# A change to a kernel

A Trainium2 kernel in Tile. Each change is traced through the code before it is run; then its result is given, and at the end why.

## The inputs

From the reference program:

~~~python
kernel_name = 'mk_macaron_d1_jaxref_r8_7cb82f'
~~~

The reference program's inputs, by name, type and shape:

~~~text
L0_attn_x: float32 [1, 2048, 128]
L0_attn_norm1_g: float32 [128]
L0_attn_norm1_b: float32 [128]
L0_attn_qkv_w: float32 [384, 128]
L0_attn_proj_w: float32 [128, 128]
L0_attn_proj_b: float32 [128]
L0_attn_norm2_g: float32 [128]
L0_attn_norm2_b: float32 [128]
L0_attn_fc1_w: float32 [512, 128]
L0_attn_fc1_b: float32 [512]
L0_attn_fc2_w: float32 [128, 512]
L0_attn_fc2_b: float32 [128]
L0_ffn_Wqkv: float32 [6, 128, 3072]
L0_ffn_q_scale: float32 [6, 64]
L0_ffn_k_scale: float32 [6, 64]
L0_ffn_Wo: float32 [6, 1024, 128]
L0_ffn_ln_g: float32 [6, 128]
L0_ffn_ln_b: float32 [6, 128]
L0_ffn_W1: float32 [6, 128, 682]
L0_ffn_b1: float32 [6, 682]
L0_ffn_W2: float32 [6, 341, 128]
L0_ffn_b2: float32 [6, 128]
~~~

## The kernel

This version passes the check below.

~~~python
from contextlib import ExitStack
import concourse.bass as bass
import concourse.tile as tile
from concourse import mybir
from concourse._compat import with_exitstack
F32 = mybir.dt.float32
BF16 = mybir.dt.bfloat16
AF = mybir.ActivationFunctionType
ALU = mybir.AluOpType
AX = mybir.AxisListType
PSUM = bass.MemoryType.PSUM
P = 128
N = 2048
DEPTH = 6
HEADS = 16
DH = 64
INNER = HEADS * DH
WIN = 32
CH = 512
NCH = N // CH
AC = 256
NAC = N // AC
SQ = 64
SK = SQ + WIN
STEPS = 4
DI = 341
LASTI = DI - 2 * P
HID = 512
LN_EPS = 1e-5
@with_exitstack
def kernel_body(ctx: ExitStack, tc: tile.TileContext, a: dict, out: bass.AP):
    nc = tc.nc
    const = ctx.enter_context(tc.tile_pool(name="const", bufs=1))
    xo = const.tile([P, N], F32, name="xo")
    for c in range(NCH):
        nc.sync.dma_start(xo[:, c * CH : (c + 1) * CH], a["xT"][:, c * CH : (c + 1) * CH])
    rot = const.tile([P, 2, 3, AC], F32, name="rot")
    nc.sync.dma_start(rot.rearrange("p s r t -> p (s r t)"), a["rot"])
    qks = const.tile([P, DEPTH, 2, 2], F32, name="qks")
    nc.sync.dma_start(qks.rearrange("p l s h -> p (l s h)"), a["qks"])
    band = const.tile([P, 2, SK], BF16, name="band")
    nc.sync.dma_start(band, a["band"])
    ident_b = const.tile([P, P], BF16, name="ident_b")
    nc.sync.dma_start(ident_b, a["ident_b"])
    sq_consts = const.tile([P, 4, P], F32, name="sq_consts")
    nc.sync.dma_start(sq_consts, a["squares"])
    ident, hmask, sel_r, rot_m = (sq_consts[:, i, :] for i in range(4))
    sel = const.tile([P, 5, 32], F32, name="sel")
    nc.sync.dma_start(sel, a["sel"])
    lvec = const.tile([P, DEPTH, 9], F32, name="lvec")
    nc.sync.dma_start(lvec, a["lvec"])
    avec = const.tile([P, 10], F32, name="avec")
    nc.sync.dma_start(avec, a["avec"])
    mean_w = const.tile([P, P], F32, name="mean_w")
    nc.vector.memset(mean_w, 1.0 / P)
    eps_ln = const.tile([P, 1], F32, name="eps_ln")
    nc.vector.memset(eps_ln, LN_EPS)
    xa = const.tile([P, N + 1], F32, name="xa")
    xf = const.tile([P, N + 1], F32, name="xf")
    for t in (xa, xf):
        nc.gpsimd.memset(t[:, 0:1], 0.0)
    rnk = [const.tile([P, 2, P], F32, name=f"rnk{i}") for i in range(2)]
    for t in rnk:
        nc.gpsimd.memset(t, 0.0)
    def halves(t0, n):
        return ((slice(0, 64), slice(t0, t0 + n)), (slice(64, P), slice(t0 + 1, t0 + n + 1)))
    def mean_var(pool, ps, src, xc, nm):
        mean_ps = ps(f"mean_{nm}")
        nc.tensor.matmul(mean_ps, mean_w, src, start=True, stop=True)
        nc.vector.tensor_tensor(xc, src, mean_ps, ALU.subtract)
        sq = pool.tile([P, CH], F32, tag="lnsq", name=f"lnsq_{nm}", bufs=1)
        nc.scalar.activation(sq, xc, AF.Square)
        return sq
    def variances(sq, var):
        for j in range(4):
            nc.tensor.matmul(
                var[:, j : j + 1], sq[:, j * P : (j + 1) * P], mean_w[:, 0:1],
                start=True, stop=True,
            )
    def broadcast(ps, rstd, nm):
        rb = ps(f"rb_{nm}")
        for j in range(4):
            nc.tensor.matmul(
                rb[:, j * P : (j + 1) * P],
                rstd[:, j : j + 1].to_broadcast([P, P]),
                ident,
                start=True,
                stop=True,
            )
        return rb
    def layernorm(pool, ps, src, name, put):
        xc = pool.tile([P, N], F32, tag="xc", name=f"xc_{name}", bufs=1)
        var_ps = ps(f"var_{name}")
        for c in range(NCH):
            sq = mean_var(pool, ps, src(c), xc[:, c * CH : (c + 1) * CH], f"{name}_{c}")
            variances(sq, var_ps[:, 4 * c : 4 * c + 4])
        rstd = pool.tile([P, 4 * NCH], F32, tag="rstd", name=f"rstd_{name}", bufs=2)
        nc.scalar.activation(rstd, var_ps[:, 0 : 4 * NCH], AF.Sqrt, bias=eps_ln)
        nc.vector.reciprocal(rstd, rstd)
        for c in range(NCH):
            rb = broadcast(ps, rstd[:, 4 * c : 4 * c + 4], f"{name}_{c}")
            put(c, xc[:, c * CH : (c + 1) * CH], rb)
    def ffn_module(m, last):
        with ExitStack() as st:
            wp = st.enter_context(tc.tile_pool(name=f"w{m}", bufs=1))
            def load_qk(l, g):
                w = wp.tile([P, 4, P], F32, tag=f"wqk{g}", name=f"wqk{g}_{m}_{l}")
                nc.sync.dma_start(w, a["Wqk"][l].rearrange("p (g f) -> p g f", g=4)[:, g, :]
                                  .rearrange("p (u f) -> p u f", u=4))
                return w
            def load_v(l, j):
                w = wp.tile([P, CH], F32, tag=f"wv{j}", name=f"wv{j}_{m}_{l}")
                nc.sync.dma_start(w, a["Wv"][l, :, j * CH : (j + 1) * CH])
                return w
            def load_o(l):
                w = wp.tile([P, 8, P], F32, tag="wo", name=f"wo_{m}_{l}")
                nc.sync.dma_start(w, a["Wo"][l].rearrange("(c p) f -> p c f", p=P))
                return w
            def load_ffn(l):
                w1 = wp.tile([P, 2, DI], F32, tag="w1", name=f"w1_{m}_{l}")
                w2 = wp.tile([P, 3, P], F32, tag="w2", name=f"w2_{m}_{l}")
                nc.sync.dma_start(w1, a["W1"][l].rearrange("p (s f) -> p s f", s=2))
                nc.sync.dma_start(
                    w2[:, 0:2, :], a["W2"][l, 0 : 2 * P, :].rearrange("(c p) f -> p c f", p=P)
                )
                nc.sync.dma_start(w2[0:LASTI, 2, :], a["W2"][l, 2 * P : DI, :])
                return w1, w2
            wqk = [load_qk(0, g) for g in range(4)]
            wv = [load_v(0, j) for j in range(2)]
            wo = load_o(0)
            wf = load_ffn(0)
            with ExitStack() as ln:
                lp = ln.enter_context(tc.tile_pool(name=f"ln{m}", bufs=2))
                lps = ln.enter_context(tc.tile_pool(name=f"lps{m}", bufs=4, space=PSUM))
                def put(c, xc, rb):
                    for rows, cols in halves(c * CH, CH):
                        nc.vector.tensor_tensor(xa[rows, cols], xc[rows], rb[rows], ALU.mult)
                layernorm(
                    lp,
                    lambda nm: lps.tile([P, CH], F32, tag="s", name=nm),
                    lambda c: xo[:, c * CH : (c + 1) * CH],
                    f"o{m}",
                    put,
                )
            work = st.enter_context(tc.tile_pool(name=f"work{m}", bufs=2))
            ps_sim = st.enter_context(tc.tile_pool(name=f"ps_sim{m}", bufs=3, space=PSUM))
            ps_small = st.enter_context(tc.tile_pool(name=f"ps_small{m}", bufs=4, space=PSUM))
            ps_ss = st.enter_context(tc.tile_pool(name=f"ps_ss{m}", bufs=1, space=PSUM))
            def small(name):
                return ps_small.tile([P, CH], F32, tag="small", name=name)
            tabs = {}
            def tables(l, s):
                t = work.tile([P, 4, AC], F32, tag="tab", name=f"tab{s}_{m}_{l}", bufs=3)
                for i, (r, half) in enumerate(((0, 0), (1, 0), (2, 1), (0, 1))):
                    nc.gpsimd.tensor_scalar(
                        t[:, i, :], rot[:, s, r, :], qks[:, l, s, half : half + 1], None, ALU.mult
                    )
                tabs[l, s] = t
            chunks = {}
            def chunk(l, c):
                if (l, c) not in chunks:
                    chunks[l, c] = {"nm": f"{m}_{l}_{c}"}
                return chunks[l, c]
            def project(l, c, g, s):
                d = chunk(l, c)
                nm = f"{d['nm']}_{g}"
                if g == 0 and s == 0:
                    d["q"] = work.tile([P, 2, 4, AC], F32, tag="abq", name=f"abq_{nm}", bufs=1)
                if g % 2 == 0 and s == 1:
                    d["k", g // 2] = work.tile(
                        [P, 2, 2, AC], F32, tag="abk", name=f"abk_{nm}", bufs=3
                    )
                xs = xa[:, c * AC : (c + 1) * AC]
                ps = small(f"p{s}_{nm}")
                ps3 = ps.rearrange("p (u t) -> p u t", u=2)
                for u in range(2):
                    nc.tensor.matmul(
                        ps3[:, u, :], wqk[g][:, 2 * s + u, :], xs, start=True, stop=True
                    )
                prod = work.tile([P, 2, 2, AC], F32, tag="prod", name=f"prod{s}_{nm}", bufs=2)
                nc.vector.tensor_tensor(
                    prod,
                    ps3.unsqueeze(2).to_broadcast([P, 2, 2, AC]),
                    tabs[l, s].rearrange("p (u v) t -> p u v t", u=2),
                    ALU.mult,
                )
                sq = work.tile([P, 2, AC], F32, tag="sq", name=f"sq{s}_{nm}", bufs=4)
                nc.scalar.activation(sq, ps3, AF.Square)
                d["sq", g, s] = sq
                to = d["q"][:, :, g, :] if s == 0 else d["k", g // 2][:, :, g % 2, :]
                nc.gpsimd.tensor_tensor(to, prod[:, 0], prod[:, 1], ALU.add)
                if c == NAC - 1 and s == 1 and l + 1 < DEPTH:
                    wqk[g] = load_qk(l + 1, g)
            def square_sums(l, c, g):
                d = chunk(l, c)
                if g == 0:
                    d["ss"] = ps_ss.tile([P, CH], F32, tag="ss", name=f"ss_{d['nm']}")
                for u in range(4):
                    nc.tensor.matmul(
                        d["ss"][32 * u : 32 * u + 32, 0:AC],
                        sel[:, g, :],
                        d["sq", g, u // 2][:, u % 2, :],
                        start=(g == 0), stop=(g == 3),
                    )
            def values_proj(l, c, i):
                d = chunk(l, c)
                t, j = divmod(i, 2)
                ti = 2 * c + t
                nm = f"{d['nm']}_{i}"
                if j == 0:
                    d["v", t] = work.tile([P, INNER], F32, tag="v", name=f"v_{nm}", bufs=2)
                v = d["v", t]
                ps = small(f"pv_{nm}")
                nc.tensor.matmul(ps, xa[:, ti * P : (ti + 1) * P], wv[j], start=True, stop=True)
                nc.scalar.copy(v[:, j * CH : (j + 1) * CH], ps)
                if c == NAC - 1 and t == 1 and l + 1 < DEPTH:
                    wv[j] = load_v(l + 1, j)
            def values_windows(l, c, t):
                d = chunk(l, c)
                ti = 2 * c + t
                nm = f"{d['nm']}_{t}"
                v = d["v", t]
                ve = work.tile([SK, INNER], F32, tag="ve", name=f"ve_{nm}", bufs=2)
                vo = work.tile([SK, INNER], F32, tag="vo", name=f"vo_{nm}", bufs=2)
                if ti == 0:
                    nc.gpsimd.memset(ve[0:WIN, :], 0.0)
                else:
                    vp = d["v", 0] if t else chunks[l, c - 1]["v", 1]
                    nc.sync.dma_start(ve[0:WIN, :], vp[96:P, :])
                nc.sync.dma_start(ve[WIN:SK, :], v[0:64, :])
                nc.sync.dma_start(vo, v[WIN:P, :])
                d["vs", t] = (ve, vo)
            def gather_q(l, c):
                d = chunk(l, c)
                h = work.tile([P, 8, AC], F32, tag="hq", name=f"hq_{d['nm']}")
                d["hq"] = h
                for j in range(4):
                    for u in range(2):
                        r = 64 * (j % 2) + 32 * u
                        nc.sync.dma_start(
                            h[r : r + 32, j // 2 :: 2, :], d["q"][32 * j : 32 * j + 32, u]
                        )
            def gather_k(l, c, g2):
                d = chunk(l, c)
                if g2 == 0:
                    d["hk"] = work.tile([P, 8, WIN + AC], F32, tag="hk", name=f"hk_{d['nm']}")
                for j in range(4):
                    for u in range(2):
                        r = 64 * (j % 2) + 32 * u
                        first = 4 * g2 + j // 2
                        nc.sync.dma_start(
                            d["hk"][r : r + 32, first : first + 3 : 2, WIN:],
                            d["k", g2][32 * j : 32 * j + 32, u],
                        )
            def norms_a(l, c):
                d = chunk(l, c)
                nm = d["nm"]
                ss = work.tile([P, AC], F32, tag="ss", name=f"sss_{nm}", bufs=1)
                nc.vector.tensor_copy(ss, d["ss"][:, 0:AC])
                d["sss"] = ss
            def norms_b(l, c):
                d = chunk(l, c)
                nm, ss = d["nm"], d["sss"]
                nt = small(f"nt_{nm}")
                for t in range(2):
                    nc.tensor.matmul(
                        nt[:, 32 * t : 32 * t + 32], ss[:, t * P : (t + 1) * P], sel[:, 4, :],
                        start=True, stop=True,
                    )
                n = work.tile([P, 2, 2, HEADS], F32, tag="n", name=f"n_{nm}", bufs=1)
                nc.vector.tensor_scalar(
                    n.rearrange("p t s h -> p (t s h)"), nt[:, 0:64], 1e-24, None, ALU.max
                )
                d["n"] = n
            def norms_c(l, c):
                d = chunk(l, c)
                nm, n = d["nm"], d["n"]
                nc.scalar.activation(n, n, AF.Sqrt)
                rq = work.tile([P, 2, HEADS], F32, tag="rq", name=f"rq_{nm}", bufs=2)
                nc.vector.reciprocal(rq, n[:, :, 0, :])
                d["rq"] = rq
                rk = rnk[c % 2]
                nc.vector.reciprocal(
                    rk.rearrange("p t (g r) -> p t g r", g=4)[:, :, :, 0:4],
                    n[:, :, 1, :].rearrange("p t (g j) -> p t g j", g=4),
                )
            def spread_norms(l, c):
                d = chunk(l, c)
                nm = d["nm"]
                rt = small(f"rt_{nm}")
                for t in range(2):
                    nc.tensor.transpose(rt[:, t * P : (t + 1) * P], rnk[c % 2][:, t, :], ident)
                rts = work.tile([P, AC], F32, tag="rts", name=f"rts_{nm}", bufs=1)
                nc.vector.tensor_copy(rts, rt[:, 0:AC])
                d["rts"] = rts
            def scale_keys(l, c, g2):
                d = chunk(l, c)
                nm, rts = d["nm"], d["rts"]
                rs = [small(f"r_{nm}_{2 * g2 + i}") for i in range(2)]
                for i in range(2):
                    rows = slice(32 * (2 * g2 + i), 32 * (2 * g2 + i) + 32)
                    nc.tensor.matmul(
                        rs[i][:, 0:AC], sel_r[rows, :], rts[rows, :], start=True, stop=True
                    )
                for i in range(2):
                    k = d["k", g2][:, :, i, :]
                    nc.vector.tensor_tensor(
                        k, k, rs[i][:, 0:AC].unsqueeze(1).to_broadcast([P, 2, AC]), ALU.mult
                    )
                gather_k(l, c, g2)
            def earlier_keys(l, c):
                d = chunk(l, c)
                first = d["hk"][:, :, 0:WIN]
                if c == 0:
                    nc.gpsimd.memset(first, 0.0)
                    return
                ps = small(f"pk_{d['nm']}")
                ps3 = ps[:, 0 : 8 * WIN].rearrange("p (h t) -> p h t", h=8)
                nc.tensor.matmul(
                    ps3, rot_m, chunks[l, c - 1]["hk"][:, :, AC:], start=True, stop=True
                )
                nc.scalar.copy(first, ps3)
            def similarities(l, c, step):
                d = chunk(l, c)
                t, h8 = divmod(step, 2)
                nm = f"{d['nm']}_{step}"
                mask = band[:, 0 if 2 * c + t == 0 else 1, :].unsqueeze(1).to_broadcast([P, 4, SK])
                sims = [ps_sim.tile([P, CH], F32, tag="sim", name=f"sim_{nm}_{p}") for p in range(2)]
                sims = [s[:, 0 : 4 * SK].rearrange("p (i k) -> p i k", k=SK) for s in sims]
                for par in range(2):
                    nc.tensor.matmul(
                        sims[par], ident_b, mask, start=True, stop=False, skip_group_check=True
                    )
                for i in range(4):
                    for s in range(2):
                        for par in range(2):
                            rows = slice(64 * par, 64 * par + 64)
                            at = t * P + SQ * s
                            nc.tensor.matmul(
                                sims[par][SQ * s : SQ * s + SQ, i, :],
                                d["hq"][rows, 4 * h8 + i, at : at + SQ],
                                d["hk"][rows, 4 * h8 + i, at : at + SK],
                                start=False, stop=True, skip_group_check=True,
                            )
                d["sims", step] = sims
                st8 = work.tile([P, 2, 2, 4], F32, tag="st8", name=f"st8_{nm}", bufs=3)
                d["st8", step] = st8
                rq = d["rq"][:, t, 8 * h8 : 8 * h8 + 8].rearrange("p (i r) -> p r i", r=2)
                for par in range(2):
                    nc.vector.tensor_reduce(
                        st8[:, 0, par, :], sims[par], AX.X, ALU.max, negate=True
                    )
                    nc.vector.tensor_tensor(
                        st8[:, 0, par, :], st8[:, 0, par, :], rq[:, par, :], ALU.mult
                    )
            def exponentials(l, c, step, par):
                d = chunk(l, c)
                t, h8 = divmod(step, 2)
                if par == 0:
                    d["e", step] = work.tile(
                        [P, 2, 4, SK], F32, tag="e", name=f"e_{d['nm']}_{step}", bufs=3
                    )
                e, st8 = d["e", step], d["st8", step]
                rq = d["rq"][:, t, 8 * h8 : 8 * h8 + 8].rearrange("p (i r) -> p r i", r=2)
                for i in range(4):
                    nc.scalar.activation(
                        e[:, par, i, :], d["sims", step][par][:, i, :], AF.Exp,
                        bias=st8[:, 0, par, i : i + 1],
                        scale=rq[:, par, i : i + 1],
                        accum_out=st8[:, 1, par, i : i + 1],
                    )
            def normalised(l, c, step):
                d = chunk(l, c)
                st8 = d["st8", step]
                nc.vector.reciprocal(st8[:, 1], st8[:, 1])
                ef = d["e", step].rearrange("p r i k -> p (r i) k")
                nc.gpsimd.tensor_tensor(
                    ef, ef,
                    st8[:, 1].rearrange("p r i -> p (r i)").unsqueeze(2).to_broadcast([P, 8, SK]),
                    ALU.mult,
                )
            def transposed(l, c, step, par):
                d = chunk(l, c)
                nm = f"{d['nm']}_{step}"
                if par == 0:
                    d["eT", step] = work.tile([SK, 8, P], F32, tag="eT", name=f"eT_{nm}")
                te = small(f"te_{nm}_{par}")
                te3 = te.rearrange("p (i q) -> p i q", q=P)
                for i in range(4):
                    nc.tensor.transpose(te3[0:SK, i, :], d["e", step][:, par, i, :], ident)
                nc.vector.tensor_copy(d["eT", step][:, 4 * par : 4 * par + 4, :], te3[0:SK])
            def values(l, c, step):
                d = chunk(l, c)
                t, h8 = divmod(step, 2)
                nm = f"{d['nm']}_{step}"
                if h8 == 0:
                    d["oT", t] = work.tile([P, 8, P], F32, tag="oT", name=f"oT_{nm}", bufs=3)
                av = small(f"av_{nm}")
                av3 = av.rearrange("p (i q) -> p i q", q=P)
                for i in range(4):
                    for s in range(2):
                        for par in range(2):
                            h = 8 * h8 + 2 * i + par
                            nc.tensor.matmul(
                                av3[64 * par : 64 * par + 64, i, SQ * s : SQ * s + SQ],
                                d["vs", t][s][:, h * DH : (h + 1) * DH],
                                d["eT", step][:, 4 * par + i, SQ * s : SQ * s + SQ],
                                start=True, stop=True,
                            )
                nc.scalar.copy(d["oT", t][:, 4 * h8 : 4 * h8 + 4, :], av3)
            def output(l, c, t):
                nonlocal wo
                d = chunk(l, c)
                y = small(f"y_{d['nm']}_{t}")
                for i in range(8):
                    nc.tensor.matmul(
                        y[:, 0:P], wo[:, i, :], d["oT", t][:, i, :], start=(i == 0), stop=(i == 7)
                    )
                for rows, cols in halves(c * AC + t * P, P):
                    nc.vector.tensor_tensor(xf[rows, cols], y[rows, 0:P], xa[rows, cols], ALU.add)
                if t == 1 and c == NAC - 1 and l + 1 < DEPTH:
                    wo = load_o(l + 1)
            def feed_forward(l, f):
                nonlocal wf
                nm = f"{m}_{l}_{f}"
                t0 = f * CH
                xc = work.tile([P, CH], F32, tag="xc", name=f"xc_{nm}", bufs=1)
                sq = mean_var(work, small, xf[:, t0 : t0 + CH], xc, nm)
                yield
                var = small(f"var_{nm}")
                variances(sq, var)
                yield
                rstd = work.tile([P, 4], F32, tag="rstd", name=f"rstd_{nm}", bufs=2)
                nc.scalar.activation(rstd, var[:, 0:4], AF.Sqrt, bias=eps_ln)
                nc.vector.reciprocal(rstd, rstd)
                yield
                rb = broadcast(small, rstd, nm)
                nc.vector.tensor_tensor(xc, xc, rb, ALU.mult)
                nc.gpsimd.tensor_scalar(
                    xc, xc, lvec[:, l, 0:1], lvec[:, l, 1:2], ALU.mult, ALU.add
                )
                yield
                w1, w2 = wf
                h = work.tile([P, 3, CH], F32, tag="h", name=f"h_{nm}", bufs=1)
                for j in range(3):
                    r = P if j < 2 else LASTI
                    ps = [small(f"pf_{nm}_{j}_{s}") for s in range(2)]
                    for s in (1, 0):
                        nc.tensor.matmul(
                            ps[s][:r], w1[:, s, j * P : j * P + r], xc, start=True, stop=True
                        )
                    gate = work.tile([P, CH], F32, tag="gate", name=f"gate_{nm}_{j}", bufs=1)
                    nc.scalar.activation(
                        gate[:r], ps[1][:r], AF.Gelu, bias=lvec[:r, l, 6 + j : 7 + j]
                    )
                    nc.vector.scalar_tensor_tensor(
                        h[:r, j, :], ps[0][:r], lvec[:r, l, 3 + j : 4 + j], gate[:r],
                        ALU.add, ALU.mult,
                    )
                    yield
                y = small(f"yf_{nm}")
                for j in range(3):
                    r = P if j < 2 else LASTI
                    nc.tensor.matmul(
                        y, w2[:r, j, :], h[:r, j, :], start=(j == 0), stop=(j == 2)
                    )
                for rows, cols in halves(t0, CH):
                    nc.vector.scalar_tensor_tensor(
                        xa[rows, cols], y[rows], lvec[rows, l, 2:3], xf[rows, cols],
                        ALU.add, ALU.add,
                    )
                if l + 1 == DEPTH:
                    at = slice(t0, t0 + CH)
                    for rows, cols in halves(t0, CH):
                        nc.vector.scalar_tensor_tensor(
                            xo[rows, at], xa[rows, cols], 0.5, xo[rows, at], ALU.mult, ALU.add
                        )
                    if last:
                        nc.sync.dma_start(out[:, at], xo[:, at])
                elif f == NCH - 1:
                    wf = load_ffn(l + 1)
            plan = {}
            def at(step, pos, fn, *args):
                plan.setdefault(step, []).append((pos, len(plan[step]) if step in plan else 0, fn, args))
            def more(gen):
                next(gen, None)
            per = STEPS * NAC
            for l in range(DEPTH):
                for c in range(NAC):
                    t0 = per * l + STEPS * c
                    if c == 0:
                        at(t0 - 10, 46, tables, l, 0)
                        at(t0 - 8, 46, tables, l, 1)
                    for g in range(4):
                        for s in range(2):
                            at(t0 - 7 + g, 20 + 2 * s, project, l, c, g, s)
                        at(t0 - 7 + g, 70, square_sums, l, c, g)
                        at(t0 - 3 + g, 50, values_proj, l, c, g)
                    for t in range(2):
                        at(t0 - 2 + 2 * t, 62, values_windows, l, c, t)
                    at(t0 - 3, 1, gather_q, l, c)
                    at(t0 - 3, 2, norms_a, l, c)
                    at(t0 - 3, 24, norms_b, l, c)
                    at(t0 - 2, 5, norms_c, l, c)
                    at(t0 - 2, 26, spread_norms, l, c)
                    at(t0 - 2, 52, scale_keys, l, c, 0)
                    at(t0 - 2, 58, scale_keys, l, c, 1)
                    at(t0 - 1, 56, earlier_keys, l, c)
                    for s in range(STEPS):
                        at(t0 + s, 10, similarities, l, c, s)
                        at(t0 + s, 12, exponentials, l, c, s, 0)
                        at(t0 + s, 25, exponentials, l, c, s, 1)
                        at(t0 + s, 45, normalised, l, c, s)
                        at(t0 + s + 1, 40, transposed, l, c, s, 0)
                        at(t0 + s + 1, 41, transposed, l, c, s, 1)
                        at(t0 + s + 1, 60, values, l, c, s)
                    for t in range(2):
                        at(t0 + 3 + 2 * t, 55, output, l, c, t)
                for f in range(NCH):
                    gen = feed_forward(l, f)
                    t0 = per * l + 8 * f
                    for step, pos in (
                        (10, 57), (11, 57), (11, 66), (12, 57),
                        (14, 57), (16, 57), (18, 57), (20, 57),
                    ):
                        at(t0 + step, pos, more, gen)
            with tc.manual_schedule():
                for step in sorted(plan):
                    for _, _, fn, args in sorted(plan[step], key=lambda it: it[:2]):
                        fn(*args)
    def linear_module():
        with ExitStack() as st:
            wp = st.enter_context(tc.tile_pool(name="wl", bufs=1))
            work = st.enter_context(tc.tile_pool(name="workl", bufs=2))
            ps_small = st.enter_context(tc.tile_pool(name="ps_l", bufs=7, space=PSUM))
            ps_kv = st.enter_context(tc.tile_pool(name="ps_kv", bufs=1, space=PSUM))
            x = xa
            def small(name):
                return ps_small.tile([P, CH], F32, tag="small", name=name)
            wqkv = wp.tile([P, 3 * P], F32, name="wl_qkv")
            nc.sync.dma_start(wqkv, a["qkv_wT"])
            wproj = wp.tile([P, P], F32, name="wl_proj")
            nc.sync.dma_start(wproj, a["proj_wT"])
            wf1 = wp.tile([P, HID], F32, name="wl_fc1")
            nc.sync.dma_start(wf1, a["fc1_wT"])
            wf2 = wp.tile([P, HID // P, P], F32, name="wl_fc2")
            nc.sync.dma_start(wf2, a["fc2_wT"].rearrange("(c p) f -> p c f", p=P))
            qT = wp.tile([P, N], F32, name="wl_qT")
            def elu1(dst, src, n, nm):
                lo = work.tile([P, CH], F32, tag="lo", name=f"lo_{nm}")
                lo = lo[:, 0:n]
                nc.vector.tensor_scalar(lo, src, 0.0, None, ALU.min)
                nc.scalar.activation(lo, lo, AF.Exp)
                nc.vector.scalar_tensor_tensor(dst, src, 0.0, lo, ALU.max, ALU.add)
            def put0(c, xc, rb):
                nc.vector.tensor_tensor(x[:, c * CH : (c + 1) * CH], xc, rb, ALU.mult)
            layernorm(work, small, lambda c: xo[:, c * CH : (c + 1) * CH], "ol", put0)
            kv_ps = ps_kv.tile([P, CH], F32, tag="kv", name="kv_ps")
            def put1(c, xc, rb):
                hn = work.tile([P, CH], F32, tag="hn", name=f"hn1_{c}")
                nc.vector.tensor_tensor(hn, xc, rb, ALU.mult)
                nc.gpsimd.tensor_scalar(hn, hn, avec[:, 0:1], avec[:, 1:2], ALU.mult, ALU.add)
                ps = small(f"plq_{c}")
                nc.tensor.matmul(ps, wqkv[:, 0:P], hn, start=True, stop=True)
                elu1(qT[:, c * CH : (c + 1) * CH], ps, CH, f"q{c}")
                for j in range(4):
                    ps = small(f"plkv_{c}_{j}")
                    nc.tensor.matmul(
                        ps[:, 0 : 2 * P], hn[:, j * P : (j + 1) * P], wqkv[:, P : 3 * P],
                        start=True, stop=True,
                    )
                    k = work.tile([P, P], F32, tag="lk", name=f"lk_{c}_{j}")
                    elu1(k, ps[:, 0:P], P, f"k{c}_{j}")
                    v = work.tile([P, P + 1], F32, tag="lv", name=f"lv_{c}_{j}")
                    nc.gpsimd.memset(v[:, P : P + 1], 1.0)
                    nc.scalar.copy(v[:, 0:P], ps[:, P : 2 * P])
                    first, final = c == 0 and j == 0, c == NCH - 1 and j == 3
                    nc.tensor.matmul(kv_ps[:, 0 : P + 1], k, v, start=first, stop=final)
            layernorm(work, small, lambda c: x[:, c * CH : (c + 1) * CH], "l1", put1)
            kv = wp.tile([P, P], F32, name="wl_kv")
            nc.vector.tensor_tensor(kv, kv_ps[:, 0:P], hmask, ALU.mult)
            ksum = wp.tile([P, 1], F32, name="wl_ksum")
            nc.vector.tensor_copy(ksum, kv_ps[:, P : P + 1])
            km = wp.tile([P, P], F32, name="wl_km")
            nc.vector.tensor_scalar(km, hmask, ksum, None, ALU.mult)
            for c in range(NCH):
                cols = slice(c * CH, (c + 1) * CH)
                num, den = small(f"pln_{c}"), small(f"pld_{c}")
                nc.tensor.matmul(num, kv, qT[:, cols], start=True, stop=True)
                nc.tensor.matmul(den, km, qT[:, cols], start=True, stop=True)
                z = work.tile([P, CH], F32, tag="z", name=f"z_{c}")
                nc.vector.tensor_scalar(z, den, 1e-6, None, ALU.add)
                nc.vector.reciprocal(z, z)
                nc.vector.tensor_tensor(z, num, z, ALU.mult)
                y = small(f"ply_{c}")
                nc.tensor.matmul(y, wproj, z, start=True, stop=True)
                nc.vector.scalar_tensor_tensor(
                    x[:, cols], y, avec[:, 2:3], x[:, cols], ALU.add, ALU.add
                )
            def put2(c, xc, rb):
                cols = slice(c * CH, (c + 1) * CH)
                hn = work.tile([P, CH], F32, tag="hn", name=f"hn2_{c}")
                nc.vector.tensor_tensor(hn, xc, rb, ALU.mult)
                nc.gpsimd.tensor_scalar(hn, hn, avec[:, 3:4], avec[:, 4:5], ALU.mult, ALU.add)
                h = work.tile([P, HID // P, CH], F32, tag="lh", name=f"lh_{c}")
                for j in range(HID // P):
                    ps = small(f"pl1_{c}_{j}")
                    nc.tensor.matmul(ps, wf1[:, j * P : (j + 1) * P], hn, start=True, stop=True)
                    nc.scalar.activation(h[:, j, :], ps, AF.Gelu, bias=avec[:, 6 + j : 7 + j])
                y = small(f"pl2_{c}")
                for j in range(HID // P):
                    nc.tensor.matmul(
                        y, wf2[:, j, :], h[:, j, :], start=(j == 0), stop=(j == HID // P - 1)
                    )
                res = work.tile([P, CH], F32, tag="res", name=f"res_{c}")
                nc.vector.scalar_tensor_tensor(
                    res, y, avec[:, 5:6], x[:, cols], ALU.add, ALU.add
                )
                nc.gpsimd.tensor_tensor(xo[:, cols], xo[:, cols], res, ALU.add)
            layernorm(work, small, lambda c: x[:, c * CH : (c + 1) * CH], "l2", put2)
    def no_earlier():
        nc.gpsimd.memset(xa[64:P, 0:1], 0.0)
    ffn_module(0, False)
    linear_module()
    no_earlier()
    ffn_module(1, True)
def _shape_constants():
    import ml_dtypes
    import numpy as np
    freqs = np.arange(0, DH, 2, dtype=np.float64)
    inv = 1.0 / 10000.0 ** (freqs / DH)
    base = (freqs + 0.4 * DH) / (1.4 * DH)
    t = np.arange(AC, dtype=np.float64)[None, :]
    ang = inv[:, None] * t
    scale = base[:, None] ** ((t - AC // 2) / (WIN // 2))
    cos, sin = np.cos(ang), np.sin(ang)
    rot = np.stack(
        [
            np.stack([8.0 * cos * scale, 8.0 * sin * scale, -8.0 * sin * scale], 1),
            np.stack([cos / scale, sin / scale, -sin / scale], 1),
        ],
        1,
    )
    rot = np.tile(rot.reshape(32, -1), (4, 1)).astype(np.float32)
    back = base ** (AC / (WIN // 2))
    c, s = np.diag(back * np.cos(AC * inv)), np.diag(back * np.sin(AC * inv))
    one = np.block([[c, -s], [s, c]])
    rot_m = np.kron(np.eye(2), one)
    i, j = np.arange(SQ)[:, None], np.arange(SK)[None, :]
    near = (j >= i) & (j <= i + WIN)
    usual = np.concatenate([near, near], 0)
    first = np.concatenate([near & (j >= WIN), near], 0)
    band = np.where(np.stack([first, usual], 1), 0.0, -(2.0**100)).astype(ml_dtypes.bfloat16)
    r = np.arange(P)
    sel_r = (r[:, None] % 32 == r[None, :] // 32).astype(np.float64)
    squares = np.stack(
        [r[:, None] == r[None, :], r[:, None] // 8 == r[None, :] // 8, sel_r, rot_m], 1
    ).astype(np.float32)
    sel = np.zeros((P, 5, 32), np.float32)
    for g in range(4):
        sel[r, g, 4 * g + r // 32] = 1.0
    for u in range(4):
        for h in range(HEADS):
            sel[32 * u + h, 4, HEADS * (u // 2) + h] = 1.0
    return {
        "rot": rot,
        "band": band,
        "ident_b": np.eye(P).astype(ml_dtypes.bfloat16),
        "squares": squares,
        "sel": sel,
    }
def _laid_out(i):
    import numpy as np
    g = {k: np.asarray(v) for k, v in i.items()}
    a = _shape_constants()
    a["xT"] = g["L0_attn_x"][0].T
    w = g["L0_ffn_Wqkv"]
    qk = w[:, :, : 2 * INNER].reshape(DEPTH, P, 2, 4, 4, 2, 32)
    a["Wqk"] = qk.transpose(0, 1, 3, 2, 5, 4, 6).reshape(DEPTH, P, 2 * INNER)
    a["Wv"] = w[:, :, 2 * INNER :]
    a["Wo"] = g["L0_ffn_Wo"]
    a["W1"], a["W2"] = g["L0_ffn_W1"], g["L0_ffn_W2"]
    qks = np.stack([g["L0_ffn_q_scale"], g["L0_ffn_k_scale"]], 1).reshape(DEPTH, 2, 2, 32)
    a["qks"] = np.tile(qks.transpose(3, 0, 1, 2).reshape(32, -1), (4, 1))
    b1 = np.zeros((DEPTH, 6, P), np.float32)
    for s in range(2):
        for j in range(3):
            r = P if j < 2 else LASTI
            at = s * DI + j * P
            b1[:, 3 * s + j, :r] = g["L0_ffn_b1"][:, at : at + r]
    lvec = [g["L0_ffn_ln_g"][:, None], g["L0_ffn_ln_b"][:, None], g["L0_ffn_b2"][:, None], b1]
    a["lvec"] = np.concatenate(lvec, 1).transpose(2, 0, 1)
    names = ["norm1_g", "norm1_b", "proj_b", "norm2_g", "norm2_b", "fc2_b"]
    avec = [g[f"L0_attn_{n}"][None] for n in names] + [g["L0_attn_fc1_b"].reshape(HID // P, P)]
    a["avec"] = np.concatenate(avec, 0).T
    a["qkv_wT"], a["proj_wT"] = g["L0_attn_qkv_w"].T, g["L0_attn_proj_w"].T
    a["fc1_wT"], a["fc2_wT"] = g["L0_attn_fc1_w"].T, g["L0_attn_fc2_w"].T
    return {k: np.ascontiguousarray(v) for k, v in a.items()}
def kernel(**inputs):
    import numpy as np
    import concourse.bacc as bacc
    from concourse.bass_utils import run_bass_kernel_spmd
    nc = bacc.Bacc("TRN2", target_bir_lowering=False, num_devices=1)
    arrays, aps = {}, {}
    for name, v in _laid_out(inputs).items():
        arrays[f"in_{name}"] = v
        aps[name] = nc.dram_tensor(
            f"in_{name}", v.shape, mybir.dt.from_np(v.dtype), kind="ExternalInput"
        ).ap()
    out = nc.dram_tensor("out_xT", (P, N), F32, kind="ExternalOutput").ap()
    with tile.TileContext(nc) as tc:
        kernel_body(tc, aps, out)
    r = run_bass_kernel_spmd(nc, [arrays], core_ids=[0])
    return np.ascontiguousarray(r.results[0]["out_xT"].T)[None]
~~~

## The check

Each version is built for the chip and then run in the instruction-level simulator with its race detector on. The run must end, and the outputs must be finite and agree with the reference within bounds. A version can fail by a data race, a semaphore race, a deadlock, NaN or inf, wrong values, a read of memory that it has not written, or a refusal by the build. The simulator fills memory that was never written with NaN and refuses most reads of bytes that still belong to an earlier tile. Tile gives a tile its slot at its first write; tiles of one tag take their slots in the order in which the code first writes them, while other ready work may be reordered; a deadlock over slots is found when the kernel is built.

## Change 1, to the kernel above

~~~diff
--- before.py
+++ after.py
@@ -143,8 +143,8 @@
                     put,
                 )
             work = st.enter_context(tc.tile_pool(name=f"work{m}", bufs=2))
-            ps_sim = st.enter_context(tc.tile_pool(name=f"ps_sim{m}", bufs=3, space=PSUM))
-            ps_small = st.enter_context(tc.tile_pool(name=f"ps_small{m}", bufs=4, space=PSUM))
+            ps_sim = st.enter_context(tc.tile_pool(name=f"ps_sim{m}", bufs=2, space=PSUM))
+            ps_small = st.enter_context(tc.tile_pool(name=f"ps_small{m}", bufs=5, space=PSUM))
             ps_ss = st.enter_context(tc.tile_pool(name=f"ps_ss{m}", bufs=1, space=PSUM))
             def small(name):
                 return ps_small.tile([P, CH], F32, tag="small", name=name)
@@ -500,17 +500,17 @@
                         at(t0 - 2 + 2 * t, 62, values_windows, l, c, t)
                     at(t0 - 3, 1, gather_q, l, c)
                     at(t0 - 3, 2, norms_a, l, c)
-                    at(t0 - 3, 24, norms_b, l, c)
-                    at(t0 - 2, 5, norms_c, l, c)
-                    at(t0 - 2, 26, spread_norms, l, c)
-                    at(t0 - 2, 52, scale_keys, l, c, 0)
-                    at(t0 - 2, 58, scale_keys, l, c, 1)
-                    at(t0 - 1, 56, earlier_keys, l, c)
+                    at(t0 - 3, 31, norms_b, l, c)
+                    at(t0 - 2, 23, norms_c, l, c)
+                    at(t0 - 2, 42, spread_norms, l, c)
+                    at(t0 - 2, 59, scale_keys, l, c, 0)
+                    at(t0 - 1, 5, scale_keys, l, c, 1)
+                    at(t0 - 1, 58, earlier_keys, l, c)
                     for s in range(STEPS):
-                        at(t0 + s, 10, similarities, l, c, s)
-                        at(t0 + s, 12, exponentials, l, c, s, 0)
-                        at(t0 + s, 25, exponentials, l, c, s, 1)
-                        at(t0 + s, 45, normalised, l, c, s)
+                        at(t0 + s, 25, similarities, l, c, s)
+                        at(t0 + s, 30, exponentials, l, c, s, 0)
+                        at(t0 + s, 51, exponentials, l, c, s, 1)
+                        at(t0 + s, 56, normalised, l, c, s)
                         at(t0 + s + 1, 40, transposed, l, c, s, 0)
                         at(t0 + s + 1, 41, transposed, l, c, s, 1)
                         at(t0 + s + 1, 60, values, l, c, s)
@@ -520,8 +520,8 @@
                     gen = feed_forward(l, f)
                     t0 = per * l + 8 * f
                     for step, pos in (
-                        (10, 57), (11, 57), (11, 66), (12, 57),
-                        (14, 57), (16, 57), (18, 57), (20, 57),
+                        (11, 57), (12, 57), (14, 24), (15, 57),
+                        (16, 57), (18, 57), (20, 57), (22, 57),
                     ):
                         at(t0 + step, pos, more, gen)
             with tc.manual_schedule():
~~~

### Trace

1. Hunks, in order. Notation is step:pos, with `t0 = 32*l + 4*c` for chunks and `32*l + 8*f` for the feed-forward.
- Hunk 1: `ps_sim` (tag `sim`) goes from 3 to 2 slots, `ps_small` (tag `small`) from 4 to 5.
- Hunk 2a: `norms_b`, `norms_c`, `spread_norms`, both `scale_keys` and `earlier_keys` move later. Touched: `sss`, `n`, `rq`, `rnk`, `rts`, `abk`, `hk`, `small`.
- Hunk 2b: `similarities`, `exponentials` and `normalised` move to positions 25, 30, 51, 56. Touched: `sim`, `st8`, `e`, and, as reads, `hq`, `hk`, `rq`.
- Hunk 3: the eight `more(gen)` calls move to 11:57, 12:57, 14:24, 15:57, 16:57, 18:57, 20:57, 22:57. Touched: `xc`, `lnsq`, `rstd`, `h`, `gate`, `small`, `wf`, `xa`, `xf`.

2. PSUM space. Each tile is [128, 512] fp32, 2 KiB a partition, one bank. 2 + 5 + 1 = 8 banks, and the Trainium skill (PSUM — Partial Sum Buffer) gives 8 banks a partition. It fits.

3. Can `sim` live on two slots? `similarities` takes two tiles per step at 25. Their readers are the `tensor_reduce` calls in the same function and `exponentials` at 30 and 51 of the same step. The next pair is written at 25 of the next step, after every reader in code order. This holds from step 0 to step 191.

4. The norm chain, for chunk c = 5 (t0 = 20). `norms_a` 17:2, `norms_b` 17:31, `norms_c` 18:23, `spread_norms` 18:42, `scale_keys` 18:59 and 19:5, `earlier_keys` 19:58, `similarities` 20:25. Each writer precedes its reader. The single-slot tags `ss`, `n` and `rts` are last read by 19:5, and chunk 6 first writes them from 21:2 on.

5. Does the later `scale_keys` starve `abk` (bufs=3)? Chunk 5 writes k0 at 13:22 and k1 at 15:22; chunk 6 writes k0 at 17:22 and k1 at 19:22. The fourth tile needs one release: chunk 5's k0 is last read by `gather_k` at 18:59, before 19:22. `hk` (bufs=2) of chunk 5 is first written at 18:59; chunk 3's `hk` was last read at 15:58 by `earlier_keys` of chunk 4. `rq` (bufs=2) of chunk 3 was last read at 15:51, before 18:23. All three close.

6. `e` and `st8`. `normalised` for step s is at s:56 and `transposed` at s+1:40, so scaled values are read. At most two `e` tiles are live, against three slots.

7. Stages of `feed_forward`. The yields cut it into: 1 `mean_var`, 2 `variances`, 3 `rstd`, 4 `broadcast`, 5 to 7 the trips j = 0, 1, 2, and 8 the output. Data order:
- Stage 1 of f = 0 reads `xf[:, 0:512]` at 11:57; the last `output` for it (c = 1, t = 1) is at 9:55.
- Stage 8 writes `xa` at 22:57; layer 1's `project` of chunk 0 reads it at 25:20.
- `wf = load_ffn(l + 1)` runs at 24 + 22 = 46; layer 1 executes `w1, w2 = wf` at 32 + 16 = 48.
- `h` (bufs=1) of f is last read at 8f+22 and rewritten at 8f+24.
None of these yields stale data.

8. `xc`, one slot: `work.tile([P, CH], F32, tag="xc", ..., bufs=1)`. Is the tile of f released before the tile of f+1 is first written?
- First write: `nc.vector.tensor_tensor(xc, src, mean_ps, ALU.subtract)` in stage 1.
- Last read: `nc.tensor.matmul(ps[s][:r], w1[...], xc, ...)` for j = 2, in stage 7.
- Before the change, stage 7 of f = 0 was at 18:57 and stage 1 of f = 1 at 8 + 10 = 18:57. The sort key `it[:2]` broke the tie by insertion index, so f = 0 came first.
- After the change, stage 7 of f = 0 is at 20:57 and stage 1 of f = 1 at 8 + 11 = 19:57.
The write that needs the slot is now traced one full step before the read that frees it. The same inversion recurs at every f and across layers (f = 3 stage 7 at 44, next layer's stage 1 at 43).

9. Follow it on the engines, with `tc.manual_schedule()` issuing in the sorted order. The body of `manual_schedule` is not among the printed lines. The same skill page states that the ScalarE and VectorE queues are strict FIFO and that matmuls start and complete in program order.
- 19:57, VectorE: the subtract into `xc_0_0_1` waits for the release of `xc_0_0_0`. Later VectorE work stands behind it.
- 19:57, ScalarE: `nc.scalar.activation(sq, xc, AF.Square)` reads the new `xc` and waits on VectorE.
- 19:58, `earlier_keys(0, 5)`: the matmul into `pk` runs, and `nc.scalar.copy(first, ps3)` is queued behind the Square.
- 20:25, `similarities(0, 5, 0)`: the matmul reads `d["hk"][rows, i, 0:96]`, which includes columns 0:32 from that copy. TensorE waits on ScalarE.
- 20:57, the j = 2 matmuls that release `xc_0_0_0` come after those matmuls on TensorE.
The cycle is VectorE on TensorE 20:57, TensorE 20:25 on ScalarE 19:58, ScalarE 19:57 on VectorE.

10. Does the fifth `small` slot matter? After 19:57 the tiles `mean`, `pk` (19:58), `av` (19:60) and the two `project` tiles of chunk 6, g = 3 (20:20, 20:22) are written. All their readers are on VectorE or ScalarE behind the stalled pair. That is five held of five, so `te` at 20:40 and `pf` at 20:57 get no bank either. This is a second route to the same stall.

11. Could reordering undo it? If ready work passed the waiting subtract and Square, `mean` would hold one bank and four would rotate. `var` of f = 1 is traced after `pf` of f = 0 at 20:57 by insertion index, so tag order alone leaves no cycle. The finding therefore depends on the sorted order being kept per engine. The printed code sorts every call by step and position and wraps exactly that loop in `manual_schedule`, which is the reading taken in step 9.

12. Remaining place: `var` now holds a `small` slot from 12:57 until the Sqrt at 14:24. In between, the tiles `av`, `p0`, `p1`, `te`, `pv`, `y`, `nt` have their readers traced directly after their writers, and four other slots serve them. No operand, shape or engine is new, so no legality refusal arises.

13. Weighing. Space, `sim`, the norm chain and the data order all close. One fault stays open: the single `xc` slot is claimed at 19:57 and freed only at 20:57, first met in module 0, layer 0, between f = 0 and f = 1. With the order kept it is a cycle over a slot on every schedule, and such a cycle is found when the kernel is built, before any value is computed. The version would pass only if the scheduler moved work past the waiting write. The forecast is a deadlock.

Verdict before the run: it deadlocks (chance of passing: 17 in 100).

### Result

The version deadlocked.

~~~text
DeadlockException: Deadlock detected!
Tile xc_0_0_1_2686 (needed by I-2689, InstTensorTensor from kernel.py::70) is waiting for a slot of tag 'xc' of pool 'work0' (bufs=1); all of that tag's slots are held by xc_0_0_0_1736.
Tile ve_0_0_5_1_2816 (needed by I-2818, InstDMACopy from kernel.py::229) is waiting for a slot of tag 've' of pool 'work0' (bufs=2); all of that tag's slots are held by ve_0_0_4_1_2334, ve_0_0_5_0_2582.
If the tiles on a line above must be live at the same time, raise bufs= for their tag or give some of them another tag.
  line 711, in kernel: with tile.TileContext(nc) as tc:
~~~

## Trying a fix

Step 8 found this, and step 9 its cycle: `xc_0_0_1` wants the single slot at 19:57, while `xc_0_0_0` is read until 20:57. The `ve_0_0_5_1` line follows: `ve_0_0_4_1` awaits `values` at 20:60, behind the stall. Stage 7 must be traced before 19:57's new `xc`.

~~~diff
--- before.py
+++ after.py
@@ -522,5 +522,5 @@
                     for step, pos in (
                         (11, 57), (12, 57), (14, 24), (15, 57),
-                        (16, 57), (18, 57), (20, 57), (22, 57),
+                        (16, 57), (18, 57), (19, 57), (22, 57),
                     ):
                         at(t0 + step, pos, more, gen)
~~~

Stage 7 of f and stage 1 of f+1 now tie at 19:57; insertion order puts stage 7 first, also across layers (43:57). `gate` and `h` keep one slot in order, and `small` stays at five. A second `xc` slot was avoided: the printed tiles total about 211104 bytes, so 2048 more exceed 208 KiB. The risk left is an unseen order problem in the moved stages. Chance of passing: 90 in 100.

The patched version passed the check.

The run confirms that with stage 7 at 19:57 the slots close and the values agree; the patched version was not run on a chip. The patch cures the fault for the check and keeps the change's other moves, giving up one step between stages 6 and 7. "Stage 7 must be traced before" is too strong: a second `xc` slot would also remove this wait, given room freed elsewhere in SBUF. The byte total was not tested.

## Why change 1 failed

The deciding rule comes from the code and the message: a one-slot tag must be released before its next tile is first written, so the last read must not stand behind that write. Where the traced order is kept, a last read traced after that write must not depend on work that waits behind it. Before the change, stage 7 of f and stage 1 of f + 1 shared step 18, position 57, for f = 0, and only the insertion index in `key=lambda it: it[:2]` kept them in order. The change traces them at 20:57 and 19:57, so the write comes first.

On a chip. The build stops while the instructions are being ordered, so no program exists and nothing reaches a chip.

The trace in hindsight. Step 8 decided it, with the right tiles and steps. Step 5 holds, but it checks the release only for the fourth `abk` tile: chunk 4's k1 is last read at 15:5, so the third tile, at 17:22, also waits on a release, which has come by then. Steps 9 and 11 rested on the unprinted `manual_schedule`; the result settles that the order was kept closely enough for the stall. The message names neither the engine path of step 9 nor the `small` exhaustion of step 10. The trace did not foresee the `ve` line. The patched version again relies on a tie, now at 19:57, broken by insertion index.

To carry over. When a change retimes the stages of a pipelined generator, compare, for each tile that spans several yields, the step of its last read with the step of the first write of the instance that reuses its slot. At `bufs=1` that is the next instance. An original that passes on a tie at the same step and position has no slack.
